# A change to a kernel

A Trainium2 kernel in raw Bass. Each change is traced through the code before it is run; then its result is given, and at the end why.

## The inputs

The reference program's inputs, by name, type and shape:

~~~text
x: float32 [8, 112, 512]
ctx_2048: float32 [8, 375, 512]
L0_attn_W_K: float32 [16, 128, 512]
L0_attn_W_Q: float32 [16, 128, 512]
L0_attn_W_V: float32 [16, 128, 512]
L0_attn_W_O: float32 [512, 2048]
L0_xattn_Wq: float32 [512, 512]
L0_xattn_Wk: float32 [512, 512]
L0_xattn_Wv: float32 [512, 512]
L0_ffn_gate_w: float32 [8, 512]
L0_ffn_expert_gate: float32 [8, 352, 512]
L0_ffn_expert_up: float32 [8, 352, 512]
L0_ffn_expert_down: float32 [8, 512, 352]
L0_ffn_shared_gate: float32 [704, 512]
L0_ffn_shared_up: float32 [704, 512]
L0_ffn_shared_down: float32 [512, 704]
~~~

## The kernel

This version passes the check below. Parts that the changes do not touch are left out, as marked.

~~~python
from contextlib import ExitStack
import concourse.bass as bass
from concourse import mybir
F32 = mybir.dt.float32
F32R = mybir.dt.float32r
U32 = mybir.dt.uint32
ALU = mybir.AluOpType
ACT = mybir.ActivationFunctionType
X = mybir.AxisListType.X
NB, T, D, NT = 8, 112, 512, 896
HT = NT // 2
KC = 4
NH, DH = 16, 128
M, MC, MS = 375, 3, 125
XH = 16
VW = 34
NE, NI = 8, 352
NS = 6
BS = 256
NBLK = (2 * NT + NE * (BS - 1)) // BS
IC = ((0, 128), (128, 128), (256, 96))
WE = KC * 2 * NI + 3 * D
class Queue:
    def __init__(self, name, sem):
        self.name, self.sem, self.n, self.ops, self.met = name, sem, 0, [], {}
    def needs(self, *tokens):
        for t in tokens:
# ... lines 28 to 33 left out
            if self.met.get(key, 0) < value:
                self.met[key] = value
                self.ops.append(("wait", sem, value))
    def __call__(self, fn, *tokens, inc=True):
        self.needs(*tokens)
        if inc:
            self.n += 1
            self.ops.append(("do", fn, self.sem))
# ... lines 42 to 44 left out
    def load(self, fn, lane, *tokens):
        self.needs(*tokens)
        lane[2] += 16
        self.ops.append(("dma", fn, lane[1]))
        return (lane[0], lane[1], lane[2])
    def last(self):
        return (self.name, self.sem, self.n) if self.n else None
# ... lines 52 to 61 left out
def decoder_layer(nc, x_d, ctx_d, wqk_d, wv_d, wo_d, wqx_d, wkv_d, gw_d, moe_d, wexp_d, ident_d, mask_d, cst_d,
                  out_d):
    stack = ExitStack()
    with stack:
        place = [nc.sbuf_base + 63 & ~63]
        top = nc.sbuf_usable_end & ~31
        def sb(name, shape, dt):
            n = 4
            for s in shape[1:]:
                n *= s
            t = nc.alloc_sbuf_tensor_at(name, shape, dt, offset=place[0])
            place[0] += n + 31 & ~31
            assert place[0] <= top, (name, place[0], top)
            return t
        banks = [stack.enter_context(nc.psum_tensor(f"bank{i}", [128, 512], F32)) for i in range(8)]
        def queue(name):
            return Queue(name, stack.enter_context(nc.semaphore("q_" + name)))
        pe, act, dve, pool, sp = (queue(n) for n in ("pe", "act", "dve", "pool", "sp"))
        def lane(name):
            return [name, stack.enter_context(nc.semaphore("d_" + name)), 0]
# ... lines 82 to 93 left out
        def tt(q, out, a, b, op, *needs):
            return q(lambda e: e.tensor_tensor(out, a, b, op), *needs)
        def split(out, src, *needs, lo=None):
            th = copy_act(out[0], src, *needs)
            return tt(lo or dve, out[1], src, out[0].bitcast(F32), ALU.subtract, th)
        def pair(name, shape):
            return sb(name + "_hi", shape, F32R), sb(name + "_lo", shape, F32R)
        def at(p, *idx):
            return p[0].__getitem__(idx), p[1].__getitem__(idx)
        ident = sb("ident", [128, 128], F32)
        xs = sb("xs", [T, NB, D], F32)
# ... lines 105 to 107 left out
        ve = sb("ve", [128, NB], F32)
        rstd = sb("rstd", [128, NB], F32)
        rt = [sb(f"rt{i}", [128, 16], F32) for i in range(2)]
        epsc = sb("epsc", [128, 2], F32)
# ... lines 112 to 116 left out
        base = place[0]
# ... lines 118 to 120 left out
        def rsqrt_start(y, v, t, *free):
            t = act(lambda e: e.activation(y, v, ACT.Ln), t, *free)
            return act(lambda e: e.activation(y, y, ACT.Exp, scale=-0.5), t)
# ... lines 124 to 129 left out
        xn_use = [2]
        xn_free = [None, None]
        n_xn = [0]
        def ln_stats(rows, j, R, *needs):
            t = dve(lambda e: e.bn_stats(st[0:R, j, :], rows), *needs)
            t = dve(lambda e: e.bn_aggr(mv[0:R, j, :], st[0:R, j, :]), t)
            return dve(lambda e: e.tensor_scalar(ve[0:R, j:j + 1], mv[0:R, j, 1:2], 1e-5, None, ALU.add), t)
        def ln_scale(rows, j, R, t_rstd):
            i, r = n_xn[0] % xn_use[0], n_rt[0] % 2
            n_xn[0] += 1
            n_rt[0] += 1
            t = rt_free[r] = rsqrt_end(rstd[0:R, j:j + 1], ve[0:R, j:j + 1], rt[r][0:R, 0:1], t_rstd, rt_free[r])
            return i, dve(lambda e: e.tensor_scalar(xn[i][0:R, :], rows, mv[0:R, j, 0:1], rstd[0:R, j:j + 1],
                                                    ALU.subtract, ALU.mult), t, xn_free[i])
        def ln_turn(i, t, R, bank, free, x_free, at0):
            for k in range(KC):
                tp = tr(bank[:, k * R:(k + 1) * R], xn[i][0:R, k * 128:(k + 1) * 128], ident[0:R, 0:R],
                        t, t_id, free, inc=k == KC - 1)
            xn_free[i] = tp
            to = at(xT, slice(None), slice(None), slice(at0, at0 + R))
            src = bank[:, 0:KC * R].rearrange("p (k t) -> p k t", k=KC)
# ... lines 151 to 153 left out
        NA = 7
        xa = sb("xa", [128, NA, D], F32)
        mask = sb("mask", [T, T], F32)
        xn.append(sb("xn1", [128, D], F32))
        place_f = place[0]
        wqk_f = [sb(f"wqk_f{i}", [128, KC, 256], F32) for i in range(2)]
        wqx_f = nc.alloc_sbuf_tensor_at("wqx_f", [128, KC, D], F32, offset=place_f)
        place_w = place[0]
        wqk = [pair(f"wqk{i}", [128, KC, 256]) for i in range(2)]
# ... lines 163 to 176 stand in the diff
        end_a = place[0]
        ctx = [pair(f"ctx{i}", [128, KC, MS]) for i in range(2)]
        start_p = place[0]
        assert start_p <= top - 32768
        place[0] = top - 32768
        wkv = pair("wkv", [128, KC, 2, D])
        l_x = [lane(f"x{i}") for i in range(NA)]
        l_c, l_m = lane("ident"), lane("mask")
        l_wqk = [lane("wqk0"), lane("wqk1")]
        l_wv, l_wo, l_wx, l_wq, l_g, l_z = (lane(n) for n in ("wv", "wo", "wx", "wq", "g", "z"))
        wqk_stage = [None, None]
        wv_stage = wo_stage = None
# ... lines 189 to 196 stand in the diff
        def prep_wqk(h, free):
            i = h % 2
            t = sp.load(lambda e: e.dma_start(wqk_f[i][:, :, :], wqk_d[h]), l_wqk[i], wqk_stage[i])
            t = split(at(wqk[i], slice(None)), wqk_f[i][:, :, :], t, free, lo=pool)
            wqk_stage[i] = t
            return t
        def prep_wv(p, free):
            nonlocal wv_stage
            t = sp.load(lambda e: e.dma_start(wv_f[:, :, :], wv_d[p]), l_wv, wv_stage)
            wv_stage = split(at(wv, slice(None)), wv_f[:, :, :], t, free, lo=pool)
            return wv_stage
        def prep_wo(p, free):
            nonlocal wo_stage
            t = sp.load(lambda e: e.dma_start(wo_f[:, :, :], wo_d[p]), l_wo, wo_stage)
            wo_stage = split(at(wo, slice(None)), wo_f[:, :, :], t, free, lo=pool)
            return wo_stage
        t_wqk = [None] * NH
        t_pj = [None] * NH
# ... lines 215 to 221 left out
        t_xT = [None] * NA
# ... lines 223 to 242 left out
        t_wop = prep_wo(0, None)
        def project_qk(h):
# ... lines 245 to 259 left out
        t_v = [None] * (NH // 2)
# ... lines 261 to 279 left out
        def scores(h):
# ... lines 281 to 296 left out
        def normalise(h):
            for g in range(2):
                t = dve(lambda e, g=g: e.reciprocal(rc[g][:, :], rs[g][:, :]), t_sm[g])
                t_pn[g] = tt(dve, pp[g][:, :, :], pp[g][:, :, :],
                             rc[g][:, :].unsqueeze(2).to_broadcast([T, 4, T]), ALU.mult, t)
        t_pt = [None, None]
        def transpose_p(h):
            for g in range(2):
                for c in range(4):
                    t = tr(TB[g][0:T, c * T:(c + 1) * T], pp[g][:, c, :], ident[0:T, 0:T], t_pn[g], tb_free[g],
                           inc=c == 3)
                t_pt_pe[g] = t
                f = copy_act if g else copy_dve
                tb_free[g] = t_pt[g] = f(pt[g][:, :], TB[g][0:T, 0:4 * T], t, t_av[h - 1] if h else None)
        t_wo_pe = None
        t_z = None
        def weighted_v(h):
            nonlocal t_z
            o = (h % 2) * 128
            t_done = [t_z]
            for g in range(2):
                i = pj_next()
                for c in range(4):
                    t = mm(PJ[i][:, c * T:(c + 1) * T], vv[h // 2 % 2][:, 4 * g + c, o:o + 128],
                           pt[g][:, c * T:(c + 1) * T], True, True, t_pt[g], t_v[h // 2], pj_free[i], inc=c == 3)
                pj_free[i] = split(at(zT, slice(None), h % 2, slice(g * HT, g * HT + HT)), PJ[i][:, 0:HT], t, t_wo_pe)
            t_av[h] = t
# ... lines 324 to 330 stand in the diff
            while r < T:
                j, p = (b * T + r) // 128, (b * T + r) % 128
                n = min(T - r, 128 - p)
# ... lines 334 to 361 stand in the diff
                                              wkv_d[:, k * 1024:(k + 1) * 1024]), l_wx, stage)
            t_wkv.append(split(at(wkv, slice(None), k), wv_f[:, :, :].rearrange("p (a b) n -> p a (b n)", a=2),
                               t, lo=pool))
        l_cx = [lane("cx0"), lane("cx1")]
        t_ctx = {}
        project_qk(0)
# ... lines 368 to 376 stand in the diff
                t_wvp = prep_wv(h // 2 + 1, t_vpe)
            if h == 4:
                t_clear = sp.load(lambda e: e.dma_start(
# ... lines 380 to 454 stand in the diff
        ab_free = s_free[1]
        n_kb, n_sx, n_tx, n_ep = [0], [0], [0], [0]
        def turn(c, n):
# ... lines 458 to 474 stand in the diff
        kx = "q"
        def rows_pe(u, m):
            b, hf = u // 2, u % 2
            i, r = turn(n_kb, 2), turn(n_row, 2)
# ... lines 479 to 485 left out
            else:
                j = (b * MC + m) % 4
                for k in range(KC):
                    t = mm3(KB[i][0:MS, :], at(ctx[j], slice(None), k, slice(None)),
                            at(wkv, slice(None), k, hf, slice(None)), k == 0, k == KC - 1,
                            t_ctx[b, m], t_wkv, kb_free[i], inc=k == KC - 1)
                ctx_use[j] = t
# ... lines 493 to 500 stand in the diff
                               vb_free[u % 2], t_one)
# ... lines 502 to 509 stand in the diff
                t_vb[u] = tt(dve, vl, KB[i][0:MS, 256:512].rearrange("p (h d) -> p h d", d=16), vh.bitcast(F32),
                             ALU.subtract, t_v, vb_free[u % 2])
        def rows_root(u, m):
            i, r, R, t = rows[u, m][0:4]
            t = act(lambda e: e.activation(rr[r][0:R, :], ss[r][0:R, :], ACT.Ln, scale=1.0 / 16, bias=epsc[0:R, 0:1]),
# ... lines 515 to 530 stand in the diff
            if m == kx:
                hi, lo, first = o[:, :, 0:2, :], o[:, :, 2:4, :], o[:, :, 0, :]
            else:
                o = o.rearrange("p h (a c) d -> p h a c d", c=2)
# ... lines 535 to 541 stand in the diff
            for c in range(2):
                i = turn(n_tx, 2)
                for g in range(4):
                    tp = tr(TX[i][:, g * R:(g + 1) * R], s[:, 4 * c + g, :], ident[0:R, 0:R], t, tx_free[i], inc=g == 3)
                src = TX[i][:, 0:4 * R].rearrange("p (g t) -> p g t", g=4)
                if m == kx:
                    for o in range(2):
                        tx_free[i] = copy_act(qT[u % 2][64 * o:64 * o + 64, 4 * c:4 * c + 4, o, :],
                                              src[64 * o:64 * o + 64], tp, qT_free[u % 2], t_zero)
                    t_qT[u] = tx_free[i]
                else:
# ... lines 553 to 559 stand in the diff
        n_ee = [0]
        n_oo = [0]
        LO_POOL = (0, 1)
        def score_pe(u, q):
            for m in range(MC):
# ... lines 565 to 584 left out
        def value_pe(u, q):
# ... lines 586 to 594 left out
            if q == 3:
                vb_free[u % 2] = t
            outs[u, q] = t
        def value_copy(u, q):
            nonlocal ab_free
            i = turn(n_oo, 2)
# ... lines 601 to 607 stand in the diff
            for c in range(4):
                tp = tr(SX[j][0:T, c * VW:(c + 1) * VW], oo[i][:, c * T:(c + 1) * T], ident[0:VW, 0:VW], t,
                        sx_free[j], inc=c == 3)
            oo_free[i] = tp
# ... lines 612 to 626 left out
        t_ln = [None] * NB
# ... lines 628 to 631 left out
        def second_norm(b, part):
# ... lines 633 to 658 left out
        def gate(b, part):
            i = b % 2
            j = turn(n_tx, 2)
            if part == 5:
                for k in range(KC):
                    t = mm3(TX[j][0:NE, 0:T], at(gw, slice(None), k, slice(None)),
                            at(xT, slice(None), k, slice(b * T, (b + 1) * T)), k == 0, k == KC - 1,
                            t_xT3[b], t_gw, tx_free[j], inc=k == KC - 1)
                tx_free[j] = t_lg[b] = copy_act(lT[i][:, :], TX[j][0:NE, 0:T], t, t_lT[i])
# ... lines 668 to 676 stand in the diff
                project()
            if old and not first:
                rows_turn(*old)
            if mid:
                rows_sum(*mid)
# ... lines 682 to 706 left out
            if norm and norm[2] > 4:
                norm[0](*norm[1:])
            if quad:
                value_pe(*quad)
# ... lines 711 to 727 stand in the diff
        norms = {}
        for b in range(NB):
            for i, part in enumerate((0, 1, 3)):
                norms[8 * b - 1 + i] = (second_norm, b + 1, part) if b + 1 < NB else None
# ... lines 732 to 738 stand in the diff
                n *= d
            assert offset % 32 == 0 and offset + n <= top, (name, offset, n, top)
            return nc.alloc_sbuf_tensor_at(name, shape, dt, offset=offset)
        SC = KC * 256 + D
        o = top - 32768
        F = [None, over("F1", [128, WE], F32, o)]
        sf = [over(f"sf{i}", [128, SC], F32, o + i * SC * 4) for i in range(2)]
        o += WE * 4
# ... lines 747 to 752 stand in the diff
        t_sf, t_we = {}, {}
        def chunk_load(n, c, *needs):
            i = c % 2
            t_sf[n, c] = sp.load(lambda e: e.dma_start(sf[i][:, :], moe_d[c]), l_sf[i], sf_free[i], *needs)
        def chunk_split(n, c, m, *needs):
            i, j = c % 2, c % 3
            w = ring[n][j]
            t = copy_act(w[0][:, :], sf[i][:, :], t_sf[n, c], slot_free[j], *needs)
            tb = tt(dve, w[1][:, m:], sf[i][:, m:], w[0][:, m:].bitcast(F32), ALU.subtract, t)
# ... lines 762 to 821 stand in the diff
            for a in parts:
                g = turn(n_gu, 4)
                for k in range(KC):
                    o = k * 256 + a * 128
                    t = mm3(GU[g][:, 0:HT], at(w, slice(None), slice(o, o + 128)),
                            at(xT, slice(None), k, slice(n * HT, n * HT + HT)), k == 0, k == KC - 1,
                            t_we[n, c], t_xT3[4 * n:4 * n + 4], gu_free[g], inc=k == KC - 1)
                t_up[n, c, a] = (g, t)
        def up_act(n, c):
            (g, tg), (u, tu) = t_up.pop((n, c, 0)), t_up.pop((n, c, 1))
            j = c % 2
            t = act(lambda e: e.activation(sg[j][:, :], GU[g][:, 0:HT], ACT.Silu), tg, sg_free[j])
            gu_free[g] = t
            t = tt(dve, hh[j][:, :], sg[j][:, :], GU[u][:, 0:HT], ALU.mult, t, tu, hh_free[j])
            gu_free[u] = sg_free[j] = t
            hh_free[j] = t_hs[n, c] = split(at(hs[j], slice(None), slice(None)), hh[j][:, :], t, hs_free[j])
        def down(n, c):
            w = ring[n][c % 3]
            j = c % 2
            for b in range(4):
                t = mm3(AC[b][0:T, :], at(hs[j], slice(None), slice(b * T, (b + 1) * T)),
                        at(w, slice(None), slice(1024, 1536)), c == 0, c == NS - 1, t_hs[n, c], ac_free[b], inc=True)
                if c == NS - 1:
# ... lines 845 to 875 stand in the diff
            return small[name][:, 0:8]
        def each(ap):
            return ap.unsqueeze(2).to_broadcast([T, NB, NE])
        def reduce(out, in_, op, *needs):
            return dve(lambda e: e.tensor_reduce(out, in_, X, op), *needs)
        pr, p2, eq, oh, oc, sc = m3("pr"), m3("p2"), m3("eq"), [m3("oh0"), m3("oh1")], m3("oc"), m3("sc")
# ... lines 882 to 898 left out
        t = dve(lambda e: e.scalar_tensor_tensor(p2, oh[0], -2.0, pr, ALU.mult, ALU.add), t0)
        t_m2, t1 = largest(p2, v("m2"), 1, t)
        t_oc = t = tt(dve, oc, oh[0], oh[1], ALU.add, t0, t1)
        cum = small["cum"][:, :].rearrange("p (b e) -> p b e", e=NE)
# ... lines 903 to 911 stand in the diff
        mm(GU[R][0:T, 0:64], tab[:, T:2 * T], small["cum"][:, 0:64], False, True, t_cum, t_ones)
        t_rank = mm(cnt, tab[:, T:2 * T], small["cum"][:, 64:72], True, True, inc=True)
        chunk_load(0, 3)
        chunk_split(0, 3, 1024)
# ... lines 916 to 926 left out
        le = small["le"][0:1, :].rearrange("p (j e) -> p j e", e=NE)
        t_le = tt(dve, le, small["cb"][0:1, 0:8].unsqueeze(1).to_broadcast([1, NBLK, NE]), numbers, ALU.is_le, t)
        t_le = reduce(small["fs"][0:1, 0:NBLK], le, ALU.add, t_le)
        t_eid = dve(lambda e: e.tensor_scalar(eid[:, :], small["fs"][0:1, 0:NBLK], float(NE - 1), None, ALU.min), t_le)
        t = tt(dve, v("cb"), v("cb"), v("n"), ALU.subtract, t, t_le)
        t = dve(lambda e: e.scalar_tensor_tensor(p2, small["cb"][:, 0:8].unsqueeze(1).to_broadcast([T, NB, NE]),
                                                 float(BS), GU[R][0:T, 0:64].rearrange("p (b e) -> p b e", e=NE),
                                                 ALU.mult, ALU.add), t)
        gu_free[R] = t
        t_slot = [t_eid]
        for k in range(2):
            ts = tt(dve, sc if k else eq, oh[k], p2, ALU.mult, t)
            t_slot.append(reduce(small["fs"][:, 8 * k:8 * k + 8], sc if k else eq, ALU.add, ts, t_eid))
        t_slot = copy_dve(slot[:, :, :], small["fs"][:, :].rearrange("p (k b) -> p k b", k=2), t_slot)
        yb = [yg[i][0:T, :] for i in range(4)] + [xg[i // 2][0:T, i % 2, :] for i in range(4)]
# ... lines 942 to 947 stand in the diff
            for k in range(2):
                ts = pool.load(lambda e, b=b, k=k: e.indirect_dma_start(
                    slots_d, bass.IndirectOffsetOnAxis(ap=slot[:, k, b:b + 1], axis=0), yb[b], None),
                    l_yg[b], t, t_slot, t_clear)
            t_scatter.append(ts)
        F_free = [done_b, None]
# ... lines 954 to 956 left out
        def expert_load(j):
            def go(e):
                r = e.value_load(eid[0:1, j:j + 1], min_val=0, max_val=NE - 1)
                return e.dma_start(F[j % 2][:, :], wexp_d[bass.DynSlice(r, 1), :, :].rearrange("o p n -> (o p) n"))
            if j < NBLK:
                t_F[j] = sp.load(go, l_F[j % 2], t_eid, F_free[j % 2])
                t_E[j] = []
# ... lines 964 to 977 left out
        def rows_load(j):
            if j < NBLK:
                t_xg[j] = sp.load(lambda e: e.dma_start(
# ... lines 981 to 996 stand in the diff
        expert_split(0, 1)
        up_pe(0, 5)
        down(0, 4)
        up_act(0, 5)
        expert_split(0, 2)
# ... lines 1002 to 1007 stand in the diff
        for b in range(4):
            ac_free[b] = t_xs[b] = tt(dve, xs[:, b, :], xs[:, b, :], AC[b][0:T, :], ALU.add, t_ac[b], t_rowsx)
        def turn_x(j):
            nonlocal t_xgT, xgT_free
# ... lines 1012 to 1014 left out
            for c in range(2):
# ... lines 1016 to 1019 left out
                src = AC[2 + c][:, :].rearrange("p (k t) -> p k t", k=KC)
                to = at(xgT, slice(None), slice(None), slice(c * 128, c * 128 + 128))
# ... lines 1022 to 1025 left out
        hT_free = [list(hs_free)]
        t_y = []
        hb_free = [list(sg_free) + list(hh_free) for _ in range(2)]
# ... lines 1029 to 1072 left out
        for j in range(NBLK):
            if j == NBLK - 1:
                assert j % 2 == 1
                sf_free[:] = [list(F_free[1])] * 2
                slot_free[1:3] = [E_free[0]] * 2
                chunk_load(1, 0)
                chunk_load(1, 1)
# ... lines 1080 to 1087 stand in the diff
            b, k = back[n]
            i = n % 8
            t_back[n] = pool.load(lambda e: e.indirect_dma_start(
                yb[i], None, y_d, bass.IndirectOffsetOnAxis(ap=slot[:, k, b:b + 1], axis=0)),
# ... lines 1092 to 1130 left out
def kernel(x, ctx_2048, L0_attn_W_K, L0_attn_W_Q, L0_attn_W_V, L0_attn_W_O, L0_xattn_Wq, L0_xattn_Wk, L0_xattn_Wv,
# ... lines 1132 to 1143 left out
    wk, wq, wv = (np.asarray(a) for a in (L0_attn_W_K, L0_attn_W_Q, L0_attn_W_V))
    wqk = inner(np.concatenate([wq, wk], axis=1))
    wvp = inner(wv.reshape(NH // 2, 2 * DH, D))
    wo = np.asarray(L0_attn_W_O).T.reshape(NH // 2, 2, DH, D).transpose(0, 2, 1, 3)
    ctx = inner(np.asarray(ctx_2048).reshape(NB, MC, MS, D))
# ... lines 1149 to 1151 left out
    wqx = inner(L0_xattn_Wq).reshape(128, KC * D)
    gw = inner(L0_ffn_gate_w)
# ... lines 1154 to 1166 left out
    row = np.concatenate([NE - e, (e[None, :] <= e[:, None]).reshape(-1), np.repeat(np.arange(NBLK), NE)])
# ... lines 1168 to 1181 left out
~~~

## The check

Each version is built for the chip and then run in the instruction-level simulator with its race detector on. The run must end, and the outputs must be finite and agree with the reference within bounds. A version can fail by a data race, a semaphore race, a deadlock, NaN or inf, wrong values, a read of memory that it has not written, or a refusal by the build. The simulator fills memory that was never written with NaN and refuses most reads of bytes that still belong to an earlier tile.

## Change 1, to the kernel above

~~~diff
--- before.py
+++ after.py
@@ -163,14 +163,20 @@
         wqx = [nc.alloc_sbuf_tensor_at(f"wqx{i}", [128, KC, D], F32R, offset=place_w + i * KC * D * 4) for i in range(2)]
         wv_f = sb("wv_f", [128, KC, 256], F32)
         wv = pair("wv", [128, KC, 256])
+        place_wo = place[0]
         wo_f = sb("wo_f", [128, 2, D], F32)
+        ctx_f = [nc.alloc_sbuf_tensor_at(f"ctx_f{i}", [128, KC, MS], F32, offset=place_wo + i * 2048) for i in range(2)]
+        place_w2 = place[0]
         wo = pair("wo", [128, 2, D])
+        place_qk = place[0]
         qk = [sb(f"qk{i}", [128, 2, NT], F32) for i in range(2)]
         vv = [sb(f"vv{i}", [T, NB, 256], F32) for i in range(2)]
         sm = [sb(f"sm{i}", [T, 4, T], F32) for i in range(2)]
         pp = [sb(f"pp{i}", [T, 4, T], F32) for i in range(2)]
         pt = [sb(f"pt{i}", [T, 4 * T], F32) for i in range(2)]
+        place_z = place[0]
         zT = pair("zT", [128, 2, NT])
+        place_z2 = place[0]
         nm = [sb(f"nm{i}", [T, 4], F32) for i in range(2)]
         rs = [sb(f"rs{i}", [T, 4], F32) for i in range(2)]
         rc = [sb(f"rc{i}", [T, 4], F32) for i in range(2)]
@@ -189,8 +195,9 @@
         PJ, SB_, TB = banks[0:4], banks[4:6], banks[6:8]
         pj_free, s_free, tb_free = [None] * 4, [None] * 2, [None] * 2
         n_pj = [0]
+        pj_use = [0, 1, 2, 3]
         def pj_next():
-            i = n_pj[0] % 4
+            i = pj_use[n_pj[0] % len(pj_use)]
             n_pj[0] += 1
             return i
         ISQ = 1.0 / float(DH) ** 0.5
@@ -324,7 +331,7 @@
             t_z = pj_free[i]
         t_res = list(t_x)
         l_r = [lane(f"r{b}") for b in range(NB)]
-        t_rows = []
+        t_rows = [None] * NB
         t_n2 = {}
         def batch_rows(b):
             r = 0
@@ -334,28 +341,16 @@
                 t = sp.load(lambda e, r=r, j=j, p=p, n=n: e.dma_start(xs[r:r + n, b, :], xa[p:p + n, j, :]),
                             l_r[b], t_res[j])
                 r += n
-            t_rows.append(t)
-        def project_o(p):
+            t_rows[b] = t
+        def project_o(p, tiles=range(NA)):
             nonlocal t_wo_pe
-            for j in range(NA):
+            for j in tiles:
                 i = pj_next()
                 for c in range(2):
                     t = mm3(PJ[i][:, :], at(zT, slice(None), c, slice(j * 128, (j + 1) * 128)),
                             at(wo, slice(None), c, slice(None)), c == 0, c == 1, t_z, t_wop, pj_free[i], inc=c == 1)
                 pj_free[i] = t_res[j] = tt(dve, xa[:, j, :], xa[:, j, :], PJ[i][:, :], ALU.add, t, t_res[j])
-                if p == NH // 2 - 1:
-                    last_rows(j)
             t_wo_pe = t
-        def last_rows(j):
-            for b in range(NB):
-                if ((b + 1) * T - 1) // 128 == j:
-                    batch_rows(b)
-            if j == 3:
-                t_n2[0] = ln_stats(xs[:, 0, :], 0, T, t_rows[0], t_xT[NA - 1])
-                t_n2[0] = rsqrt_start(rstd[0:T, 0:1], ve[0:T, 0:1], t_n2[0])
-            if j == 5:
-                xn_use[0] = 1
-                t_n2[0] = ln_scale(xs[:, 0, :], 0, T, t_n2[0])
         t_wkv = []
         def prep_wkv(k, stage):
             t = sp.load(lambda e: e.dma_start(wv_f[:, :, :].rearrange("p a n -> p (a n)"),
@@ -368,9 +363,21 @@
         t_vpe = project_v(0)
         scores(0)
         normalise(0)
-        for h in range(NH):
-            if h + 1 < NH:
-                project_qk(h + 1)
+        ctx_stage = [None, None]
+        ctx_use = [None] * 4
+        def ctx_load(b, m):
+            n = b * MC + m
+            i = n % 2
+            if b < NB:
+                t_ctx[b, m] = sp.load(lambda e: e.dma_start(ctx_f[i][:, :, :], ctx_d[b, m]), l_cx[i], ctx_stage[i])
+        def ctx_split(b, m):
+            n = b * MC + m
+            i, j = n % 2, n % 4
+            if b < NB:
+                ctx_stage[i] = t_ctx[b, m] = split(at(ctx[j], slice(None)), ctx_f[i][:, :, :], t_ctx[b, m], ctx_use[j],
+                                                   lo=pool)
+        for h in range(NH - 1):
+            project_qk(h + 1)
             if h + 2 < NH:
                 t_wqk[h + 2] = prep_wqk(h + 2, t_pj[h])
             if h % 2 == 0 and h + 2 < NH:
@@ -380,75 +387,64 @@
                     slots_d.rearrange("(p r) (c d) -> p (r c) d", p=128, d=128),
                     zt[:, :].unsqueeze(1).to_broadcast([128, NBLK * BS // 32, 128])), l_z, t_zt)
             if h >= 13:
-                prep_wkv(h - 13, t_wkv[-1] if t_wkv else wv_stage)
+                prep_wkv(2 * h - 26, t_wkv[-1] if t_wkv else wv_stage)
             transpose_p(h)
-            if h + 1 < NH:
-                scores(h + 1)
+            scores(h + 1)
             weighted_v(h)
-            if h + 1 < NH:
-                normalise(h + 1)
+            normalise(h + 1)
+            if h >= 13:
+                prep_wkv(2 * h - 25, t_wkv[-1])
             if h == NH - 2:
+                for m in range(2):
+                    ctx_split(0, m)
+                t_wqx = split([w[:, :, :] for w in wqx], wqx_f[:, :, :], t_wqx, t_pj[NH - 1], lo=pool)
+                ctx_load(0, 2)
+                ctx_load(1, 0)
+            if h % 2:
+                t_vpe = project_v(h // 2 + 1)
+                project_o(h // 2)
+                t_wop = prep_wo(h // 2 + 1, t_wo_pe)
+            if h == NH - 3:
                 t_wqx = sp.load(lambda e: e.dma_start(wqx_f[:, :, :].rearrange("p a n -> p (a n)"), wqx_d), l_wq, wqk_stage)
-            if h == NH - 1:
-                prep_wkv(3, t_wkv[-1])
-                for m in range(2):
-                    f = wo_f[:, :, :].rearrange("p a n -> p (a n)")[:, m * 512:m * 512 + 500]
-                    t = sp.load(lambda e, f=f, m=m: e.dma_start(f, ctx_d[0, m].rearrange("p a n -> p (a n)")),
-                                l_cx[m], wo_stage)
-                    t_ctx[0, m] = split(at(ctx[m], slice(None)), f.rearrange("p (a n) -> p a n", a=KC), t, lo=pool)
-                t_wqx = split([w[:, :, :] for w in wqx], wqx_f[:, :, :], t_wqx, t_pj[NH - 1], lo=pool)
-            if h % 2:
-                if h + 1 < NH:
-                    t_vpe = project_v(h // 2 + 1)
-                project_o(h // 2)
-                if h + 1 < NH:
-                    t_wop = prep_wo(h // 2 + 1, t_wo_pe)
-        done_a = [q.last() for q in (pe, act, dve, pool)]
-        xn_use[0] = 1
+                ctx_stage = [wo_stage] * 2
+                ctx_load(0, 0)
+                ctx_load(0, 1)
+        done_e, done_a = [], []
         NU = 2 * NB
-        place[0] = start_p
-        def sbl(name, shape, dt):
+        room = {
+            "xa": [base, base + NA * D * 4], "mask": [base + NA * D * 4, place_f], "wqx_f": [place_f, place_w],
+            "wv": [place_w + 2 * KC * D * 4, place_wo], "wo": [place_w2, place_qk], "mid": [place_qk, place_z],
+            "z": [place_z, place_z2], "end": [place_z2, end_a], "free": [start_p, top - 32768],
+        }
+        def sbl(name, shape, dt, where):
             n = 4
             for s in shape[1:]:
                 n *= s
-            n = n + 31 & ~31
-            for region in regions:
-                if region[0] + n <= region[1]:
-                    t = nc.alloc_sbuf_tensor_at(name, shape, dt, offset=region[0])
-                    region[0] += n
-                    return t
-            raise AssertionError((name, regions))
-        regions = [[base, base + NA * D * 4]]
-        ep = []
-        for i in range(4):
-            ep.append((sbl(f"ep{i}_hi", [MS, 4 * T], F32R), sbl(f"ep{i}_lo", [MS, 4 * T], F32R)))
-        regions = [[base + NA * D * 4, place_f], [place_w + 2 * KC * D * 4, end_a], [place_f, place_w], [start_p, top - 32768]]
-        def pairl(name, shape):
-            return sbl(name + "_hi", shape, F32R), sbl(name + "_lo", shape, F32R)
-        kT = [sbl(f"kT{i}", [128, 8, M], F32R) for i in range(2)]
-        qT = [sbl(f"qT{i}", [128, 8, 2, T], F32R) for i in range(2)]
-        vb = [sbl(f"vb{i}", [MS, MC, XH, VW], F32R) for i in range(2)]
-        kk = [sbl(f"kk{i}", [MS, XH, 4, 16], F32R) for i in range(2)]
-        ctx += [pairl(f"ctx{i}", [128, KC, MS]) for i in (2, 3)]
-        ctx_f = [sbl(f"ctx_f{i}", [128, KC, MS], F32) for i in range(2)]
-        ee = [sbl(f"ee{i}", [MS, 4 * T], F32) for i in range(3)]
-        ep += [pairl(f"ep{i}", [MS, 4 * T]) for i in (4, 5)]
-        oo = [sbl(f"oo{i}", [VW, 4 * T], F32) for i in range(2)]
-        kn = [sbl(f"kn{i}", [MS, 256], F32) for i in range(2)]
-        ss = [sbl(f"ss{i}", [MS, XH], F32) for i in range(2)]
-        rr = [sbl(f"rr{i}", [MS, XH], F32) for i in range(2)]
-        rq = [sbl(f"rq{i}", [MS, XH], F32) for i in range(2)]
-        zz = sbl("zz", [T, 4, 16], F32)
-        zc = sbl("zc", [T, 4], F32)
-        gw_f = sbl("gw_f", [128, KC, NE], F32)
-        gw = pairl("gw", [128, KC, NE])
-        lT = [sbl(f"lT{i}", [NE, T], F32) for i in range(2)]
-        lg = sbl("lg", [T, NB, NE], F32)
+            t = nc.alloc_sbuf_tensor_at(name, shape, dt, offset=room[where][0])
+            room[where][0] += n + 31 & ~31
+            assert room[where][0] <= room[where][1], (name, room)
+            return t
+        def pairl(name, shape, where):
+            return sbl(name + "_hi", shape, F32R, where), sbl(name + "_lo", shape, F32R, where)
+        kT = [sbl(f"kT{i}", [128, 8, M], F32R, "mid") for i in range(2)]
+        vb = [sbl(f"vb{i}", [MS, MC, XH, VW], F32R, "mid") for i in range(2)]
+        qT = [sbl(f"qT{i}", [128, 8, 2, T], F32R, "z") for i in range(2)]
+        kk = [sbl(f"kk{i}", [MS, XH, 4, 16], F32R, "wv") for i in range(2)]
+        ctx += [pairl(f"ctx{i}", [128, KC, MS], "wqx_f") for i in (2, 3)]
+        ep = [pairl(f"ep{i}", [MS, 4 * T], "xa" if i < 4 else "wo") for i in range(6)]
+        ee = [sbl(f"ee{i}", [MS, 4 * T], F32, w) for i, w in enumerate(("wv", "wv", "mid"))]
+        oo = [sbl(f"oo{i}", [VW, 4 * T], F32, w) for i, w in enumerate(("mid", "mask"))]
+        kn = sbl("kn", [MS, 256], F32, "free")
+        ss = [sbl(f"ss{i}", [MS, XH], F32, "mid") for i in range(2)]
+        rr = [sbl(f"rr{i}", [MS, XH], F32, "mid") for i in range(2)]
+        rq = [sbl(f"rq{i}", [MS, XH], F32, "mid") for i in range(2)]
+        zz = sbl("zz", [T, 4, 16], F32, "wv")
+        zc = sbl("zc", [T, 4], F32, "wv")
+        gw_f = sbl("gw_f", [128, KC, NE], F32, "wv")
+        gw = pairl("gw", [128, KC, NE], "mask")
+        lT = [sbl(f"lT{i}", [NE, T], F32, w) for i, w in enumerate(("wo", "mask"))]
+        lg = sbl("lg", [T, NB, NE], F32, "mid")
         t_one = None
-        t_eps = pool(lambda e: e.memset(epsc[:, 0:1], 1e-6), done_a)
-        for i in range(2):
-            pool(lambda e, i=i: e.memset(vb[i][:, :, :, 32:33].bitcast(F32), 1.0), done_a)
-            t_one = pool(lambda e, i=i: e.memset(vb[i][:, :, :, 33:34].bitcast(F32), 0.0), done_a)
         t_zero = []
         KB, SX, AB, TX = banks[0:2], banks[2:5], banks[5], banks[6:8]
         kb_free, sx_free, tx_free = pj_free[0:2], [pj_free[2], pj_free[3], s_free[0]], list(tb_free)
@@ -458,17 +454,8 @@
             i = c[0] % n
             c[0] += 1
             return i
-        ctx_stage = [done_a, done_a]
-        ctx_use = [None, None, done_a, done_a]
-        def load_ctx(b, m):
-            n = b * MC + m
-            if b >= NB:
-                return
-            i, j = n % 2, n % 4
-            t = sp.load(lambda e: e.dma_start(ctx_f[i][:, :, :], ctx_d[b, m]), l_cx[i], ctx_stage[i])
-            ctx_stage[i] = t_ctx[b, m] = split(at(ctx[j], slice(None)), ctx_f[i][:, :, :], t, ctx_use[j], lo=pool)
-        vb_free, kT_free, qT_free = [done_a] * 2, [done_a] * 2, [done_a] * 2
-        kn_free, kk_free = [done_a] * 2, [done_a] * 2
+        vb_free, kT_free, qT_free = [done_e] * 2, [done_e] * 2, [done_a] * 2
+        kn_free, kk_free = done_e, [done_e] * 2
         t_kT, t_qT, t_vb = [None] * NU, [None] * NU, [None] * NU
         rows = {}
         n_row = [0]
@@ -493,8 +480,8 @@
                 rows[u, m] = [i, r, MS, t]
         def rows_square(u, m):
             i, r, R, t = rows[u, m]
-            src = KB[i][0:R, 0:256]
-            t_s = act(lambda e: e.activation(kn[r][0:R, :], src, ACT.Square), t, kn_free[r])
+            src, to = KB[i][0:R, 0:256], kk[r][0:R, :, 0, :].bitcast(F32)
+            t_s = act(lambda e: e.activation(to, src.rearrange("p (h d) -> p h d", d=16), ACT.Square), t, kk_free[r])
             t_v = t_s
             if m != kx:
                 t_v = copy_act(vb[u % 2][:, m, :, 0:16], KB[i][0:MS, 256:512].rearrange("p (h d) -> p h d", d=16), t,
@@ -502,8 +489,7 @@
             rows[u, m] += [t_s, t_v]
         def rows_sum(u, m):
             i, r, R, t, t_s, t_v = rows[u, m]
-            t = dve(lambda e: e.tensor_reduce(ss[r][0:R, :], kn[r][0:R, :].rearrange("p (h d) -> p h d", d=16),
-                                              X, ALU.add), t_s, kn_free[r])
+            t = dve(lambda e: e.tensor_reduce(ss[r][0:R, :], kk[r][0:R, :, 0, :].bitcast(F32), X, ALU.add), t_s)
             rows[u, m][3] = t
             if m != kx:
                 vh, vl = vb[u % 2][:, m, :, 0:16], vb[u % 2][:, m, :, 16:32]
@@ -515,16 +501,17 @@
                     t, t_eps)
             rows[u, m][3] = act(lambda e: e.activation(rr[r][0:R, :], rr[r][0:R, :], ACT.Exp, scale=-0.5), t)
         def rows_finish(u, m, lo=None):
+            nonlocal kn_free
             i, r, R, t, t_s, t_v = rows[u, m]
             y, tmp, v = rr[r][0:R, :], rq[r][0:R, :], ss[r][0:R, :]
             t = dve(lambda e: e.scalar_tensor_tensor(tmp, y, -1.0 / 32, y, ALU.mult, ALU.mult), t)
             t = dve(lambda e: e.scalar_tensor_tensor(tmp, v, 16e-6, tmp, ALU.add, ALU.mult), t)
             t = dve(lambda e: e.scalar_tensor_tensor(y, tmp, 1.5, y, ALU.add, ALU.mult), t)
-            t = tt(dve, kn[r][0:R, :].rearrange("p (h d) -> p h d", d=16),
+            t = tt(dve, kn[0:R, :].rearrange("p (h d) -> p h d", d=16),
                    KB[i][0:R, 0:256].rearrange("p (h d) -> p h d", d=16),
-                   rr[r][0:R, :].unsqueeze(2).to_broadcast([R, XH, 16]), ALU.mult, t, t_s, t_v, kn_free[r])
+                   rr[r][0:R, :].unsqueeze(2).to_broadcast([R, XH, 16]), ALU.mult, t, t_s, t_v, kn_free)
             kb_free[i] = t
-            row = kn[r][0:R, :].rearrange("p (h d) -> p h d", d=16)
+            row = kn[0:R, :].rearrange("p (h d) -> p h d", d=16)
             twice = row.unsqueeze(2).to_broadcast([R, XH, 2, 16])
             o = kk[r][0:R, :, :, :]
             q_lo = lo or pool
@@ -535,7 +522,7 @@
                 hi, lo, first = o[:, :, :, 0, :], o[:, :, :, 1, :], kk[r][0:R, :, 0, :]
             t = copy_dve(hi, twice, t, kk_free[r])
             first2 = first.bitcast(F32).unsqueeze(2).to_broadcast([R, XH, 2, 16])
-            kn_free[r] = rows[u, m][3] = tt(q_lo, lo, twice, first2, ALU.subtract, t)
+            kn_free = rows[u, m][3] = tt(q_lo, lo, twice, first2, ALU.subtract, t)
         def rows_turn(u, m):
             i, r, R, t = rows.pop((u, m))[0:4]
             s = kk[r][0:R, :, :, :].bitcast(F32).rearrange("p (g h) a d -> p g (h a d)", h=2)
@@ -553,7 +540,7 @@
                     tx_free[i] = copy_act(kT[u % 2][:, 4 * c:4 * c + 4, m * MS:(m + 1) * MS], src, tp, kT_free[u % 2])
                     t_kT[u] = tx_free[i]
             kk_free[r] = tp
-        ee_free, ep_free = [done_a] * 3, [done_a + t_rows] * 6
+        ee_free, ep_free = [done_a] * 3, [[done_a, t_rows]] * 6
         oo_free = [done_a] * 2
         probs = {}
         outs = {}
@@ -601,7 +588,7 @@
             ab_free = copy_act(oo[i][:, :], AB[0:VW, 0:4 * T], outs[u, q], oo_free[i])
             outs[u, q] = (i, ab_free)
         t_zz = done_a
-        t_row2 = list(t_rows)
+        t_row2 = t_rows
         def out_pe(u, q):
             i, t = outs.pop((u, q))
             j = turn(n_sx, 3)
@@ -668,9 +655,10 @@
             else:
                 t = t_lT[i] = tr(TX[j][0:T, 0:NE], lT[i][:, :], ident[0:NE, 0:NE], t_lg[b], tx_free[j], inc=True)
                 tx_free[j] = t_lg[b] = copy_dve(lg[:, b, :], TX[j][0:T, 0:NE], t, done_a)
+        ahead = [(0, 0), (0, 1)]
         def step(new, mid, old, quad, nxt, prev, norm, first):
             def project():
-                if new:
+                if new and new not in ahead:
                     rows_pe(*new)
             boundary = nxt and nxt[1] == 0
             if first:
@@ -711,17 +699,13 @@
             if new:
                 rows_square(*new)
                 u, m = new
-                if u % 2 and m in (0, 1):
-                    load_ctx(u // 2 + 1, m + 1)
-                if u % 2 and m == 2:
-                    load_ctx(u // 2 + 2, 0)
+                if u % 2:
+                    nb, nm = (u // 2 + 1, m + 1) if m in (0, 1) else (u // 2 + 2, 0) if m == 2 else (NB, 0)
+                    ctx_load(nb, nm)
+                    ctx_split(nb, nm)
             if quad:
                 value_copy(*quad)
         t_xa = t_xT[NA - 1]
-        load_ctx(0, 2)
-        load_ctx(1, 0)
-        t_gw = sp.load(lambda e: e.dma_start(gw_f[:, :, :], gw_d), l_g, done_a)
-        t_gw = split(at(gw, slice(None)), gw_f[:, :, :], t_gw, done_a, lo=pool)
         items = [(0, 0), (0, 1), (0, 2), (0, kx)]
         items += [(u, m) for u in range(1, NU) for m in (kx, 0, 1, 2)] + [None] * 8
         quads = [(u, q) for u in range(NU) for q in range(4)] + [None]
@@ -732,7 +716,6 @@
                 norms[8 * b + 10 + i] = (third_norm, b, part)
             norms[8 * b + 13] = (gate, b, 5)
             norms[8 * b + 14] = (gate, b, 6)
-        t_ln[0] = t_n2[0][1]
         def over(name, shape, dt, offset):
             n = 4
             for d in shape[1:]:
@@ -747,6 +730,14 @@
         S0 = [over(f"S0{n}", [128, SC], F32R, o + i * SC * 4) for i, n in enumerate(("hi", "lo"))]
         S1 = [over(f"S1{n}", [128, SC], F32R, place_w + i * SC * 4) for i, n in enumerate(("hi", "lo"))]
         assert o + 2 * SC * 4 <= top and SC <= KC * D
+        sg, hh, hs = [], [], []
+        o = end_a
+        for x_ in (sg, hh):
+            x_.append(over(f"sg{o}", [128, HT], F32, o))
+            o += HT * 4
+        hs.append([over(f"hs0{n}", [128, HT], F32R, o + i * HT * 4) for i, n in enumerate(("hi", "lo"))])
+        assert o + 2 * HT * 4 <= start_p
+        hT = [over("hT0", [128, 3, BS], F32R, o)]
         ring = [[S0, S1], [S0]]
         l_sf = [lane("sf0"), lane("sf1")]
         sf_free, slot_free = [None, None], [None, None, None]
@@ -762,60 +753,11 @@
             if m:
                 t = tt(pool, w[1][:, 0:m], sf[i][:, 0:m], w[0][:, 0:m].bitcast(F32), ALU.subtract, t)
             sf_free[i] = t_we[n, c] = [t, tb]
-        LEAD = 6
-        for s in range(-LEAD, 4 * NU):
-            n = s + LEAD
-            if s == 4 * NU - 5:
-                slot_free[:2] = sf_free[:] = [pe.last()] * 2
-                chunk_load(0, 0)
-                chunk_load(0, 1)
-            if s >= 4 * NU - 3 and s < 4 * NU - 1:
-                chunk_split(0, s - 4 * NU + 3, 1024)
-            if s == 2 - LEAD:
-                for part in (3, 4):
-                    second_norm(0, part)
-                t_zero += [pool(lambda e, i=i: e.memset(qT[i][:, :, :, :].bitcast(F32), 0.0), done_a) for i in range(2)]
-            step(items[n], items[n - 1] if n else None, items[n - 2] if n > 1 else None, quads[s] if s >= 0 else None,
-                 quads[s + 1] if s >= -1 else None, quads[s - 1] if s >= 1 else None, norms.get(s), s < 0)
-        place[0] = base
-        xg = [sb(f"xg{i}", [128, 2, D], F32) for i in range(2)]
-        xgT = pair("xgT", [128, KC, BS])
-        E, EW = [None, None], [None, None]
-        for i in (1, 0):
-            EW[i] = place[0]
-            E[i] = pair(f"E{i}", [128, WE])
-        F[0] = sb("F0", [128, WE], F32)
-        o = place_w + 2 * SC * 4
-        assert EW[1] <= place_w and o + 2 * SC * 4 <= EW[0]
-        ring[0].append([over(f"S2{n}", [128, SC], F32R, o + i * SC * 4) for i, n in enumerate(("hi", "lo"))])
-        for k in range(2):
-            ring[1].append([over(f"S{k + 3}{n}", [128, SC], F32R, EW[0] + (2 * k + i) * SC * 4)
-                            for i, n in enumerate(("hi", "lo"))])
-        sg = [sb(f"sg{i}", [128, HT], F32) for i in range(2)]
-        hh = [sb(f"hh{i}", [128, HT], F32) for i in range(2)]
-        o = place[0]
-        hs = [pair(f"hs{i}", [128, HT]) for i in range(2)]
-        hT = [over(f"hT{i}", [128, 3, BS], F32R, o + i * 3 * BS * 4) for i in range(2)]
-        yg = [sb(f"yg{i}", [128, D], F32) for i in range(4)]
-        tab = sb("tab", [T, 2 * T + NE + NE * NE + NBLK * NE], F32)
-        small = {}
-        for n, w in (("pr", 64), ("p2", 64), ("eq", 64), ("oh0", 64), ("oh1", 64), ("oc", 64), ("sc", 64),
-                     ("le", NBLK * NE), ("cum", 72), ("mx", 8), ("m1", 8), ("m2", 8), ("f", 8), ("n", 8), ("cb", 8),
-                     ("fs", 16)):
-            small[n] = sb("t_" + n, [T, w], F32)
-        assert place[0] <= top - 32768
-        l_F = [lane("F0"), lane("F1")]
-        l_xg = [lane("xg0"), lane("xg1")]
-        l_yg, l_yo = [lane(f"yg{i}") for i in range(8)], [lane(f"yo{i}") for i in range(4)]
-        l_out, l_tab = lane("out"), lane("tab")
         GU, AC = [banks[0], banks[1], banks[6], banks[7]], banks[2:6]
-        gu_free = kb_free + tx_free
-        TX[:] = banks[3:5]
-        tx_free[:] = sx_free[1:3]
+        gu_free, ac_free = [None] * 4, [None] * 4
         n_gu = [0]
         t_hs = {}
-        hs_free = [None, None]
-        sg_free, hh_free = [None, None], [None, None]
+        hs_free, sg_free, hh_free = [None] * 2, [None] * 2, [None] * 2
         t_up = {}
         def up_pe(n, c, parts=(0, 1)):
             w = ring[n][c % 3]
@@ -845,31 +787,133 @@
                     t_ac[4 * n + b] = t
             hs_free[j] = slot_free[c % 3] = t
         t_ac = [None] * NB
-        up_pe(0, 0, (0,))
+        LEAD = 6
+        def run(s):
+            n = s + LEAD
+            step(items[n], items[n - 1] if n else None, items[n - 2] if n > 1 else None, quads[s] if s >= 0 else None,
+                 quads[s + 1] if s >= -1 else None, quads[s - 1] if s >= 1 else None, norms.get(s), s < 0)
+        h = NH - 1
+        rows_pe(0, 0)
+        rows_pe(0, 1)
+        pj_use[:] = [2, 3]
+        pj_free[0:2] = [None, None]
+        transpose_p(h)
+        weighted_v(h)
+        tx_free[:] = tb_free
+        done_e += [q.last() for q in (pe, act, dve, pool)]
+        t_eps = pool(lambda e: e.memset(epsc[:, 0:1], 1e-6), done_e)
+        for i in range(2):
+            pool(lambda e, i=i: e.memset(vb[i][:, :, :, 32:33].bitcast(F32), 1.0), done_e)
+            t_one = pool(lambda e, i=i: e.memset(vb[i][:, :, :, 33:34].bitcast(F32), 0.0), done_e)
+        xn_use[0] = 1
+        project_o(h // 2, (0,))
+        batch_rows(0)
+        run(-6)
+        project_o(h // 2, (1,))
+        batch_rows(1)
+        run(-5)
+        project_o(h // 2, (2,))
+        batch_rows(2)
+        t_n2[0] = ln_stats(xs[:, 0, :], 0, T, t_rows[0], t_xa)
+        t_n2[0] = rsqrt_start(rstd[0:T, 0:1], ve[0:T, 0:1], t_n2[0])
+        ctx_split(0, 2)
+        run(-4)
+        project_o(h // 2, (3,))
+        batch_rows(3)
+        second_norm(0, 2)
+        project_o(h // 2, (4,))
+        batch_rows(4)
+        second_norm(0, 3)
+        second_norm(0, 4)
+        project_o(h // 2, (5,))
+        batch_rows(5)
+        run(-3)
+        project_o(h // 2, (6,))
+        batch_rows(6)
+        batch_rows(7)
+        done_a += [q.last() for q in (pe, act, dve, pool)]
+        sx_free[0:2] = pj_free[2:4]
+        t_zero += [pool(lambda e, i=i: e.memset(qT[i][:, :, :, :].bitcast(F32), 0.0), done_a) for i in range(2)]
+        ctx_split(1, 0)
+        t_gw = sp.load(lambda e: e.dma_start(gw_f[:, :, :], gw_d), l_g, done_a)
+        for s in range(-2, 4 * NU):
+            if s == 4 * NU - 5:
+                slot_free[:2] = sf_free[:] = [pe.last()] * 2
+                hs_free[0] = sg_free[0] = hh_free[0] = pe.last()
+                chunk_load(0, 0)
+                chunk_load(0, 1)
+            if s >= 4 * NU - 4 and s < 4 * NU - 2:
+                chunk_split(0, s - 4 * NU + 4, 1024)
+            run(s)
+            if s == 0:
+                t_gw = split(at(gw, slice(None)), gw_f[:, :, :], t_gw, done_a, lo=pool)
+            if s == 4 * NU - 3:
+                gu_free[0:2] = kb_free
+                up_pe(0, 0, (0,))
+            if s == 4 * NU - 2:
+                up_pe(0, 0, (1,))
+                gu_free[2:4] = tx_free
+            if s == 4 * NU - 1:
+                up_pe(0, 1, (0,))
+        place[0] = base
+        xg = [sb(f"xg{i}", [128, 2, D], F32) for i in range(2)]
+        xgT = pair("xgT", [128, KC, BS])
+        E, EW = [None, None], [None, None]
+        for i in (1, 0):
+            EW[i] = place[0]
+            E[i] = pair(f"E{i}", [128, WE])
+        F[0] = sb("F0", [128, WE], F32)
+        o = place_w + 2 * SC * 4
+        assert EW[1] <= place_w and o + 2 * SC * 4 <= EW[0]
+        ring[0].append([over(f"S2{n}", [128, SC], F32R, o + i * SC * 4) for i, n in enumerate(("hi", "lo"))])
+        for k in range(2):
+            ring[1].append([over(f"S{k + 3}{n}", [128, SC], F32R, EW[0] + (2 * k + i) * SC * 4)
+                            for i, n in enumerate(("hi", "lo"))])
+        sg.append(sb("sg1", [128, HT], F32))
+        hh.append(sb("hh1", [128, HT], F32))
+        hT.append(over("hT1", [128, 3, BS], F32R, place[0]))
+        hs.append(pair("hs1", [128, HT]))
+        yg = [sb(f"yg{i}", [128, D], F32) for i in range(4)]
+        tab = sb("tab", [T, 2 * T + NE + NE * NE + NBLK * NE], F32)
+        small, o = {}, start_p
+        for n, w in (("pr", 64), ("p2", 64), ("eq", 64), ("oh0", 64), ("oh1", 64), ("oc", 64), ("sc", 64),
+                     ("le", NBLK * NE), ("cum", 72), ("mx", 8), ("m1", 8), ("m2", 8), ("f", 8), ("n", 8), ("cb", 8),
+                     ("fs", 16)):
+            if n in ("pr", "p2", "eq", "oh0", "mx", "m1", "m2", "f", "n", "cb"):
+                small[n] = over("t_" + n, [T, w], F32, o)
+                o += 4 * w
+            else:
+                small[n] = sb("t_" + n, [T, w], F32)
+        assert o <= top - 32768, (o, start_p, top - 32768, place[0], end_a)
+        assert place[0] <= end_a, (place[0], end_a)
+        l_F = [lane("F0"), lane("F1")]
+        l_xg = [lane("xg0"), lane("xg1")]
+        l_yg, l_yo = [lane(f"yg{i}") for i in range(8)], [lane(f"yo{i}") for i in range(4)]
+        l_out, l_tab = lane("out"), lane("tab")
         out_pe(NU - 1, 3)
         out_add(NU - 1, 3)
+        TX[:] = banks[3:5]
+        tx_free[:] = sx_free[1:3]
         third_norm(NB - 1, 0)
         third_norm(NB - 1, 1)
         third_norm(NB - 1, 2)
-        up_pe(0, 0, (1,))
-        up_pe(0, 1, (0,))
+        up_pe(0, 1, (1,))
         third_norm(NB - 1, 3)
         third_norm(NB - 1, 4)
-        up_pe(0, 1, (1,))
+        up_act(0, 0)
         gate(NB - 1, 5)
         gate(NB - 1, 6)
         done_b = [q.last() for q in (pe, act, dve, pool)]
-        ac_free = [done_b] * 4
+        ac_free[:] = [done_b] * 4
         slot_free[2] = done_b
-        hs_free = [done_b] * 2
-        sg_free, hh_free = [done_b] * 2, [done_b] * 2
+        hs_free[1] = sg_free[1] = hh_free[1] = done_b
         t_tab = sp.load(lambda e: e.dma_start(tab[:, 0:T], cst_d[:, 0:T]), l_tab, done_b)
         t_tab = sp.load(lambda e: e.dma_start(tab[:, 2 * T:], cst_d[:, T:]), l_tab, done_b)
         t_ones = pool(lambda e: e.memset(tab[:, T:2 * T], 1.0), done_b)
         t_c0 = pool(lambda e: e.memset(small["cum"][:, 0:NE], 0.0), done_b)
         chunk_load(0, 2)
-        up_act(0, 0)
         chunk_split(0, 2, 1024)
+        up_act(0, 1)
         def m3(name):
             return small[name][:, 0:64].rearrange("p (b e) -> p b e", e=NE)
         def v(name):
@@ -903,9 +947,9 @@
         for b in range(NB):
             t = tt(dve, cum[:, b + 1, :], cum[:, b, :], oc[:, b, :], ALU.add, t, t_c0)
         t_cum = t
-        up_act(0, 1)
         down(0, 0)
         up_pe(0, 2)
+        down(0, 1)
         R = turn(n_gu, 4)
         cnt = GU[R][0:T, 64:72]
         mm(GU[R][0:T, 0:64], tab[:, 0:T], small["oc"][:, :], True, False, t_oc, t_tab, gu_free[R])
@@ -942,6 +986,8 @@
         t_scatter = []
         t_rowsx = None
         for b in range(NB):
+            if b == 2:
+                up_act(0, 2)
             t = dve(lambda e, b=b: e.tensor_scalar(yb[b], xs[:, b, :], mv[0:T, b, 0:1], rstd[0:T, b:b + 1],
                                                    ALU.subtract, ALU.mult), done_b)
             t_rowsx = t
@@ -981,16 +1027,12 @@
                     xg[j % 2][:, :, :], slots_d[j * BS:(j + 1) * BS, :].rearrange("(c p) d -> p c d", p=128)),
                     l_xg[j % 2], t_scatter, xg_free[j % 2])
         expert_load(0)
-        down(0, 1)
-        up_act(0, 2)
         up_pe(0, 3)
         chunk_split(0, 4, 0)
         down(0, 2)
         up_act(0, 3)
         up_pe(0, 4)
         chunk_split(0, 5, 0)
-        F_free[1] = list(sf_free)
-        expert_load(1)
         down(0, 3)
         up_act(0, 4)
         expert_split(0, 0)
@@ -1002,6 +1044,8 @@
         expert_split(0, 3)
         rows_load(0)
         rows_load(1)
+        F_free[1] = list(sf_free)
+        expert_load(1)
         down(0, 5)
         E_free[1] = [slot_free[1], slot_free[2]]
         t_xs = [None] * NB
@@ -1080,8 +1124,8 @@
             block(j)
         t_wrote = list(yo_free)
         yb_free = list(yo_free) + [xg_free[0]] * 2 + [xg_free[1]] * 2
-        hs_free = [hT_free[0]] * 2
-        sg_free, hh_free = [hb_free[0], hb_free[1]], [hb_free[0], hb_free[1]]
+        hs_free[:] = [hT_free[0]] * 2
+        sg_free[:], hh_free[:] = hb_free, hb_free
         back = [(b, k) for b in (4, 5, 6, 7, 0, 1, 2, 3) for k in range(2)]
         t_back = {}
         def gather(n):
~~~

### Trace

1. Hunks in order.
- 163: names `place_wo`, `place_w2`, `place_qk`, `place_z`, `place_z2`; `ctx_f` now aliases `wo_f`.
- 189: `pj_next` draws banks from `pj_use`.
- 324 to 361: `t_rows` indexed by batch; `project_o` takes tiles; `last_rows` removed.
- 368 to 454: head loop ends at 14; `prep_wkv`, `wqx` and `ctx` work moved earlier; `room` places cross-attention buffers; `done_e`, `done_a` start empty.
- 458: `load_ctx` removed; free tokens become `done_e` or `done_a`.
- 493 to 541: squares go to `kk[r][:, :, 0, :]`; one `kn`.
- 553, 601: `ep_free`, `t_row2` hold the live `t_rows`.
- 668, 711: `ahead` skips two projections; `ctx_load` plus `ctx_split`; `gw` load moved.
- 732: `t_ln[0] = t_n2[0][1]` removed.
- 747: `sg[0]`, `hh[0]`, `hs[0]`, `hT[0]` placed at `end_a`.
- 762, 845: head 15 interleaved with `run(-6)` to `run(-3)`; early `up_pe`; `small` split over two regions.
- 903 to 1087: `up_act`, `down`, `expert_load(1)` reordered; lists updated in place.

2. Do the rooms fit? Per partition, in bytes:
- "xa" 14336: four `ep` pairs, 8 × 1792 = 14336, exact.
- "z" 14336: two `qT`, 2 × 7168, exact.
- "wv" (`wv_f` and `wv`, 12288): `kk` 8192, `ee` 3584, `zz` 256, `zc` 32, `gw_f` 128 = 12192.
- "wo" 8192: 7168 + `lT0` 448 = 7616.
- "mask" 448 + 2048 = 2496: `oo1` 1792, `gw` 256, `lT1` 448 = 2496, exact.
- "mid" 14336 + 16384 + 10752 = 41472: `kT` 24000, `vb` 13056, `ee2` and `oo0` 3584, `ss`/`rr`/`rq` 384, `lg` 256 = 41280.
- "wqx_f" 8192: four of 2016.
- At `end_a`: 4 × 1792 = 7168 within `ctx[0:2]`, 8064.
- At `start_p`: `kn` 1024; the `small` tiles 4 × 256 + 6 × 32 = 1216. That gap depends on `base`, whose lines are left out. Every sum that can be formed fits.

3. Aliased staging. `ctx_load(0,0/1)` runs at h = 13 after `prep_wo(7)` and waits on `wo_stage`, the pool subtract. That subtract follows the ACT copy, so both readers of `wo_f` are done, and no later `prep_wo` exists. `ctx_load(0,2)` into `ctx_f[0]` waits on the split of (0,0). The `wqx_f` load waits on `wqk_stage`, final since h = 13. The `wqx` split at h = 14 waits on `t_pj[15]`, issued at the top of that trip. `prep_wkv` gets k = 0, 1 (h = 13) and 2, 3 (h = 14); the last `prep_wv` was at h = 12. These chains hold.

4. `ctx_split(0,2)` writes `ctx[2]` over `wqx_f` with `ctx_use[2] = None`. Is the pool's read of `wqx_f` ordered before ACT's write? `done_e` took `pool.last()` after the `wqx` split, and ACT waited on `done_e` through `kk_free[0]` in `rows_square(0,0)` during `run(-6)`. The wait stands earlier in ACT's queue, which closes it. The pool half waits on that ACT copy. `ctx[3]` is covered the same way.

5. Banks. `kb_free` copies `pj_free[0:2]` after h = 14, so `rows_pe(0,0)` and `rows_pe(0,1)` wait for banks 0 and 1. `weighted_v(15)` and `project_o` then use banks 2 and 3 only. `tx_free[:] = tb_free` follows `transpose_p(15)`. `sx_free[0:2]` is refreshed before any quad runs: `nxt` starts at s = -1.

6. Early writes over attention buffers. `kT`, `vb`, `kk` and `kn` wait on `done_e`, taken after `weighted_v(15)`. `ss`, `rr` and `rq` lie over `pt`, and their writers follow the Square's token, which waited on `done_e`. `project_o` still reads `zT`, `wo` and `xa`. Their successors `qT`, `ep` and `lT0` are the question. Item (0,q) is `new` at s = -3 and `old` at s = -1, so `qT[0]` is written after `done_a` is filled. `ep_free` also carries `t_rows`, complete by then. `batch_rows(b)` needs tile (112b + 111) // 128 = 0, 1, 2, 3, 4, 5, 6, 6, matching the calls.

7. `gw_f` lies over `wv`'s low half and loads behind `done_a`. `gw` and `oo1` lie over `mask` and `xn1`. `xn_use[0] = 1` precedes `second_norm(0,2)`, so `n_xn % 1` selects `xn[0]`, and `xn1` is not touched again. The removed `ln_scale` and `t_ln[0]` are replaced by `second_norm(0, 2)`; its body is left out.

8. The Square in `kk`. `to` is `kk[r][0:R,:,0,:].bitcast(F32)`, shape [R, 16, 16], matching the rearranged PSUM source. ACT writing fp32 to SBUF at an aligned start is legal. `kk` reaches the PE only as `.bitcast(F32)` in a transpose, so no unrounded value enters a float32r matmul. `copy_dve(hi, ...)` overwrites slot 0 behind the chain `rows_sum`, `rows_root`, `rows_finish`.

The new order question is `kk_free[r]`, set in `rows_turn`. The Square for item n must be emitted after the turn of item n − 2, which shares r. In `step`, `rows_turn(*old)` under `not first` comes before `rows_square(*new)`. For s < 0 the turn lies in lines 682 to 706, left out; none is printed after `rows_square`, and line 711 opens the `if new:` block. The turn therefore precedes it.

9. `ahead`. `rows_pe` records i, r = 0 and 1 for the two items, and (0,2) takes i = 0 at s = -4. `kb_free[0]` must by then hold the token of `rows_finish(0,0)`. The same two-item spacing rules every later step, and the call sites are left out. `t_ctx[0,2]` is split before `run(-4)`. The single `kn` waits on `kn_free`, the previous low-half subtract.

10. Tail. With `LEAD = 6`, s = 59 gives n = 65; the 64 real items end at n = 63 (s = 57). So `pe.last()` at s = 59 covers the last reads of `wkv`, `wqx` and `ctx[0:2]`, which frees `sf`, `S1`, `sg[0]`, `hh[0]` and `hs[0]`. Item 63 is turned at s = 59, before `kb_free` is copied at s = 61. `up_pe(0,0,(0,))` takes bank 0, then bank 1 at s = 62. At s = 63 it takes bank 6 with `tx_free` copied after `run(62)`.

Could `run(63)` touch TX? `norms` keys: third norm 8b + 10 + i, gate 8b + 13 and 8b + 14. For b = 6 these end at 62, and b = 7 begins at 66. Second norms end at 49. Nothing uses TX at s = 63. `xT` for batches 0 to 3 is final long before.

11. `up_act(0,0)` before `done_b` uses only the `end_a` tiles. `small["pr"]` lies over `kn`; its first writer is left out. After that: `up_act(0,1)` behind `done_b`, `down(0,0)`, `up_pe(0,2)` on g = 0, 1, `down(0,1)`, R = 2 freed by `up_act(0,1)`, and `up_act(0,2)` with `hs_free[0]` from `down(0,0)`. `chunk_split(0,3)` reads `slot_free[0]` from `down(0,0)`; (0,4) reads `slot_free[1]` from `down(0,1)`. `F_free[1]` is read after `chunk_split(0,5)`, so `F1` over `sf` is guarded.

12. Weighing. No fault follows from the printed lines. The riskiest new access is ACT's write of `ctx[2]` over `wqx_f`, closed by the earlier `kk_free = [done_e] * 2` wait in `rows_square`. Next come the Square over `kk` and the unprinted gap at `start_p`. The forecast is a pass, with a race in the omitted lines as the main residual risk.

Verdict before the run: it passes the check (chance of passing: 62 in 100).

### Result

The version read memory that it had not written, or went out of bounds.

~~~text
RuntimeError: Attempt to read data for sbuf tensor lg_152 (id: 109) accessed memory that's potentially conflicting with
  - hs1_hi_183 (line 72, 
~~~

## Trying a fix

The message, cut inside its first entry, names a read of `lg` whose bytes conflict with `hs1_hi`. Relative to `base`, "mid" starts at 65984; `kT`, `vb`, `ee2`, `oo0` and the six small tiles take 41024, so `lg` is 107008 to 107264. In the tail, `xg`, `xgT`, `E`, `F0`, `sg1` and `hh1` also end at 107008, where `hs1_hi` begins. The change moved `up_act(0, 1)` ahead of the routing code, whose left-out lines likely read `lg`; its `split` writes `hs[1]` behind `done_b` alone. The fault is the placement `lg` in "mid". `lg` needs bytes untouched until routing. "wo" has 576 left, and 65408 to 65664 lies in `E0`, filled only after routing. This keeps the early `up_act`; "free" would meet the small tiles.

~~~diff
--- before.py
+++ after.py
@@ -444,5 +444,5 @@
         gw = pairl("gw", [128, KC, NE], "mask")
         lT = [sbl(f"lT{i}", [NE, T], F32, w) for i, w in enumerate(("wo", "mask"))]
-        lg = sbl("lg", [T, NB, NE], F32, "mid")
+        lg = sbl("lg", [T, NB, NE], F32, "wo")
         t_one = None
         t_zero = []
~~~

"wo" then holds 7168 + 448 + 256 = 7872 of 8192 bytes. The write of `lg` waits on `done_a`, behind the last reads of `wo`. After `done_b`, `S2`, `sg1`, `hh1`, `hs1`, `tab` and the small tiles all miss the new range, and the `E0` splits follow the routing through `t_eid`. The patch adds no wait, so a deadlock from it is excluded; a second fault in the reordered tail or in left-out lines remains possible. A pass is likelier than not. Chance of passing: 80 in 100.

The patched version passed the check.

The pass bears out that `lg` may not share the bytes of `hs1_hi` while `up_act(0, 1)` stands where the change put it, and that "wo" holds `lg`; the patched version was not run on a chip. Keeping `E0` clear until the routing has read `lg` rests on left-out lines of the expert splits, so the forecast's link through `t_eid` is a likely reading. The patch cures the fault. It adds no wait and gives up no part of the change, only 256 spare bytes of "wo".

## Why change 1 failed

Two tensors may share bytes only if each value in one has its last read before the other is written over it. The message reports a breach of this: a read of `lg` was refused because its bytes conflict with `hs1_hi`. `done_b` covers the gates' writes of `lg` but not its later read, so `hs_free[1] = done_b` gives no protection. In the original kernel `up_act(0, 1)` followed `t_cum`, likely after that read.

A chip would likely route tokens on `hs1_hi` values in place of logits (not run; the read of `lg` is left out).

The trace in hindsight. Step 11 passed the faulty call: "`up_act(0,1)` behind `done_b`". It took `done_b` to free every cross-attention buffer that the call overwrites. No printed line reads `lg`, and its last write, `gate(NB - 1, 6)`, stands just before `done_b`, so the reader of that write had to come later and `lg` was live across that barrier.

Step 2 counted "`lg` 256 = 41280" only to see that the "mid" room fits. No step laid out the allocations after `place[0] = base` against the rooms, though all those shapes are printed. The diff also shows `up_act(0, 1)` moving from after `t_cum` to before the routing code.

The sums of step 2 recount correctly. Step 12's "No fault follows from the printed lines" missed this overlap, which the printed allocations and calls show although the read itself is left out, and it ranked the wrong access as riskiest. The patched version changes one room name and leaves the order of the calls alone.

To carry over. When a change re-places buffers of one phase or moves a next-phase write earlier, list the tensors still read after the phase token and compute their byte ranges against the next phase's layout. A token such as `done_b` covers only accesses issued before it was taken.
